# A change to a kernel

A Trainium2 kernel in raw Bass for eight cores. Each change is traced through the code before it is run; then its result is given, and at the end why.

## The inputs

From the reference program:

~~~python
kernel_name = 'mk_flamingo_gated_d2_seqx_r4_2a418d'
~~~

The reference program's inputs, by name, type and shape, before any split over the cores:

~~~text
x: float32 [8, 100, 256]
ctx_768: float32 [8, 361, 192]
mask_BxS2_bk0: bool [8, 361]
g_xattn: float32 [2]
g_ffn: float32 [2]
L0_xattn_Wq: float32 [256, 512]
L0_xattn_Wk: float32 [192, 512]
L0_xattn_Wv: float32 [192, 512]
L0_xattn_Wo: float32 [512, 256]
L0_xattn_bo: float32 [256]
L0_ffn_wf: float32 [256, 256]
L0_ffn_uf: float32 [256, 256]
L0_ffn_bf: float32 [256]
L0_ffn_wi: float32 [256, 256]
L0_ffn_ui: float32 [256, 256]
L0_ffn_bi: float32 [256]
L0_ffn_wc: float32 [256, 256]
L0_ffn_uc: float32 [256, 256]
L0_ffn_bc: float32 [256]
L0_ffn_wo: float32 [256, 256]
L0_ffn_uo: float32 [256, 256]
L0_ffn_bo: float32 [256]
L0_ffn_in_c: float32 [256]
L1_xattn_ln_x_g: float32 [192]
L1_xattn_ln_x_b: float32 [192]
L1_xattn_ln_l_g: float32 [256]
L1_xattn_ln_l_b: float32 [256]
L1_xattn_qn_g: float32 [64]
L1_xattn_kn_g: float32 [64]
L1_xattn_Wq: float32 [256, 256]
L1_xattn_Wkv: float32 [512, 192]
L1_xattn_Wlkv: float32 [512, 256]
L1_xattn_Wo: float32 [256, 256]
L1_xattn_bo: float32 [256]
L1_ffn_router_w: float32 [32, 256]
L1_ffn_router_bias: float32 [32]
L1_ffn_gate_w: float32 [32, 128, 256]
L1_ffn_up_w: float32 [32, 128, 256]
L1_ffn_down_w: float32 [32, 256, 128]
L1_ffn_sgate_w: float32 [512, 256]
L1_ffn_sup_w: float32 [512, 256]
L1_ffn_sdown_w: float32 [256, 512]
~~~

## The kernel

This version passes the check below. Parts that the changes do not touch are left out, as marked.

~~~python
import concourse.bass as bass
from concourse import mybir
from contextlib import ExitStack
NCORES = 8
NB = 8
S = 100
D = 256
KD = D // 128
C = 192
CR = C - 128
L = 361
LE = L + 1
LT = 3
LP = LT * 128
LR = L - 2 * 128
H0 = 8
H1 = 4
DH = 64
I0 = H0 * DH
I1 = H1 * DH
NK1 = LP + S
NE = 32
NSH = 4
GROUP = 4
NGROUPS = (NSH + NE) // GROUP
PART = GROUP * D
EARLY_GROUPS = 2
HALVES = 5
BIG = 1e30
HEADS0 = NB * H0
LNX_G, LNX_B, LNL_G, LNL_B, QN_G, KN_G, IN_C, BF, BI, BC = 0, 2, 4, 6, 8, 9, 10, 12, 14, 16
NCOLS = 18
WF_, WI_, WC_, OVER_CELL, WO_, UO_ = 0, 1, 2, 3, 6, 7
class Jobs:
# ... lines 35 to 40 left out
        for n, (key, kind) in enumerate(seq):
# ... lines 42 to 49 left out
    def bank(self, key):
        return self.banks[self.at[key]]
    def done(self, key):
        return self.at[key] + 1
    def emptied(self, key):
        return self.count[key]
    def before(self, key):
        at = self.at[key]
        same = [n for n in range(at) if self.banks[n] is self.banks[at]]
        return self.left[same[-1]] if same else None
def build(nc, x, consts_in, ctx, ctx_t, mask, rows, w0, wo0, wffn, wlat, wctx, wo1, wrt, wmoe, ident_in, out):
    F = mybir.dt.float32
    R = mybir.dt.float32r
    BF16 = mybir.dt.bfloat16
    ALU = mybir.AluOpType
    ACT = mybir.ActivationFunctionType
    AX = mybir.AxisListType
    with ExitStack() as stack, ExitStack() as early, ExitStack() as late:
        def sb(name, shape, dt=F, where=stack):
            return where.enter_context(nc.sbuf_tensor(name, shape, dt))
        def sem(name):
            return stack.enter_context(nc.semaphore(name))
        ident = sb("ident", [128, 128])
        ROWS = 4 + NE
        consts = sb("consts", [128, ROWS + NCOLS + NB])
        rowb, colv, ownb = consts[:, 0:ROWS], consts[:, ROWS:ROWS + NCOLS], consts[:, ROWS + NCOLS:ROWS + NCOLS + NB]
        gains = sb("gains", [128, 4])
        half_bias = sb("half_bias", [128, 4])
        qk_gain = sb("qk_gain", [128, 1])
        unit = sb("unit", [128, 1])
        nhalf = sb("nhalf", [128, 16])
        twos = sb("twos", [1, S])
        bo_row = sb("bo_row", [1, D])
        onesb = sb("onesb", [1, S], BF16)
        mask8 = sb("mask8", [1, L], mybir.dt.uint8)
        maskb = sb("maskb", [1, NK1], BF16)
        bob = sb("bob", [S, 2, D])
        X = sb("X", [S, NB, D])
        Xo = sb("Xo", [S, D])
        XN0 = sb("XN0", [S, 2, D])
        XN1 = sb("XN1", [S, 2, D])
        bn = sb("bn", [S, 6])
        MV = sb("MV", [S, 4, NB, 2])
        RS = sb("RS", [S, 4, NB])
        P = sb("P", [S, 3, 512])
        PTs = sb("PTs", [128, 2, 4 * S])
        nmax = sb("nmax", [S, HEADS0 + H1])
        esum = sb("esum", [S, HEADS0 + H1])
        spare = sb("spare", [128, 2, I0])
        osb = spare[0:S, :, :]
        inverse, inverse_t = spare[0:S, 0, :], spare[:, 1, 0:4 * S]
        oTh = sb("oTh", [128, 2, 4, S], R)
        oTl = sb("oTl", [128, 2, 4, S], R)
        WF = sb("WF", [128, 8, KD, D])
        xT2 = sb("xT2", [128, 2, KD, S])
        xT2o = sb("xT2o", [128, KD, S])
        cell2 = sb("cell2", [128, 2, KD, S])
        gate_fi = sb("gate_fi", [128, 2 * KD, S])
        gate_c = sb("gate_c", [128, KD, S])
        kept = sb("kept", [128, KD, S])
        entered = sb("entered", [128, KD, S])
        Wlat = sb("Wlat", [128, KD, 3 * I1])
        Wctx = sb("Wctx", [128, 2, 2 * I1])
        Wo1 = sb("Wo1", [128, KD, D])
        Wrt = sb("Wrt", [128, KD, NE])
        kT1 = sb("kT1", [128, KD, NK1])
        V1 = sb("V1", [128, LT + 1, I1])
        scratch = sb("scratch", [128, D])
        bnc = sb("bnc", [128, LT, 6])
        mvc = sb("mvc", [128, LT, 2])
        rstdc = sb("rstdc", [128, LT])
        ssk = sb("ssk", [128, LT * H1])
        rk = sb("rk", [128, LT * H1])
        def chunks(ap, k):
            return ap.rearrange("p (k n) -> p k n", k=k)
        w_raw = [sb(f"w_raw{i}", [128, 3 * PART]) for i in range(EARLY_GROUPS)]
        HALF = KD * I0 // 2
        raw_k, raw_v, raw_q = (w_raw[0][:, i * KD * I0:(i + 1) * KD * I0] for i in range(3))
        def half_of(slot, i):
            return chunks(slot[:, i * HALF:(i + 1) * HALF], KD)
        def in_slot1(lo, n, k):
            return chunks(w_raw[1][:, lo:lo + n], k)
        ctok = in_slot1(0, LT * C, LT)
        cval = in_slot1(LT * C, 2 * LP, 2)
        kraw = in_slot1(LT * C + 2 * LP, LT * I1, LT)
        ksq = in_slot1(LT * C + 2 * LP + LT * I1, LT * I1, LT)
        W0H = sb("W0H", [128, 3, KD, I0], R, early)
        Wq0L = sb("Wq0L", [128, KD, I0], R, early)
# ... lines 138 to 148 left out
        def in_parts(i):
            return [sb(f"{n}{i}", [128, KD, GROUP * 128], R, late) for n in ("wH", "wL")]
# ... lines 151 to 158 left out
        sqs = osb[:, 1, :]
        ssq = sb("ssq", [S, 2 * H1], F, late)
        rq = sb("rq", [S, 2 * H1], F, late)
        qkn = osb[:, 0, :]
        qT1 = sb("qT1", [128, KD, S], F, late)
        P1last = sb("P1last", [S, 512], F, late)
        PT1late = sb("PT1late", [128, 2, 4 * S], F, late)
        P1 = [P[:, h, :] for h in range(H1 - 1)] + [P1last[:, :]]
        PT1 = [PTs[:, h, :] for h in range(2)] + [PT1late[:, h, :] for h in range(2)]
        o1T = sb("o1T", [128, KD, S], F, late)
# ... lines 169 to 178 left out
        late.close()
        bank = [stack.enter_context(nc.psum_tensor(f"bank{i}", [128, 512], F)) for i in range(8)]
        SLOT = [0, 2, 3, 4, 1, 0, 2, 3, 4]
        def part(g, p):
            return w_raw[SLOT[g]][:, p * PART:(p + 1) * PART]
        names = ["ld_x", "ld_xrest", "ld_small", "ld_wv", "ld_wo", "ld_ctok", "ld_l1", "ld_wf", "ld_mask", "stored",
                 "init",
                 "link",
                 "plink",
                 "tanh_g", "whi", "zeroed", "biased", "k_split", "q_split", "wv_split", "wo_split", "ct_high", "ct_split",
                 "st0", "rs0", "xn0", "st1", "rs1", "xn1",
                 "j1", "e1a", "e1v", "h1",
                 "scored", "maxed", "expd", "ptd", "pt_a", "pt_v", "pvd", "recd", "normed", "oth", "otl",
                 "celld", "own_x", "own_t",
                 "cst", "crs", "cnd", "kss", "knd", "mask_set",
                 "hx_done", "thd", "st2", "rs2", "z2d", "ztd", "zt_a", "zt_v", "qkd", "vd", "sqd", "qss", "rqd", "qknd", "qtd", "vcd", "vc_a", "vc_v",
                 "qktd", "qt_a", "kt_a", "v_a", "scored1", "maxed1", "expd1", "ptd1", "pt1_a", "pt1_v", "pvd1", "ot_a", "wod1", "st3", "rs3", "y3d", "ytd", "yt_v", "yt_a",
                 "logd", "lsub", "lexp", "w_done",
                 "w_high", "w_low", "gate_d", "up_d", "sild", "hidd", "htd", "ht_a", "downd", "summed"]
        sems = {n: sem(n) for n in names}
        (ld_x, ld_xrest, ld_small, ld_wv, ld_wo, ld_ctok, ld_l1, ld_wf, ld_mask, stored, init, link, plink,
         tanh_g, whi, zeroed, biased, k_split, q_split, wv_split, wo_split, ct_high, ct_split, st0, rs0, xn0, st1, rs1, xn1, j1, e1a, e1v, h1,
         scored, maxed, expd, ptd, pt_a, pt_v, pvd, recd, normed, oth, otl, celld, own_x, own_t, cst, crs, cnd, kss, knd, mask_set,
         hx_done, thd, st2, rs2, z2d, ztd, zt_a, zt_v, qkd, vd, sqd, qss, rqd, qknd, qtd, vcd, vc_a, vc_v, qktd, qt_a, kt_a, v_a,
         scored1, maxed1, expd1, ptd1, pt1_a, pt1_v, pvd1, ot_a, wod1, st3, rs3, y3d, ytd, yt_v, yt_a,
         logd, lsub, lexp, w_done, w_high, w_low, gate_d, up_d, sild, hidd, htd, ht_a, downd, summed) = (sems[n] for n in names)
        ld_ct = [sem("ld_ct0"), sem("ld_ct1")]
        ld_wk = [sem("ld_wk0"), sem("ld_wk1")]
        ld_wq = [sem("ld_wq0"), sem("ld_wq1")]
        ld_we = [sem(f"ld_we{g}") for g in range(NGROUPS)]
        ld_wd = [sem(f"ld_wd{g}") for g in range(5, NGROUPS)]
        def around0(p, place):
            b, c = divmod(p, H0 // 2)
            n = b + 1
            first = [[("v", b, 2)], [("xt", n), ("wo", b - 1)], [("v", n, 0), ("x1", b - 1)], [("k", n, 1)]]
            if b % 2 == 0:
                second = [[("k", b, 2), ("q", b, 1)], [("k", b, 3), ("gc", b - 2)], [("k", n, 0), ("gf", b - 1)]]
            else:
                second = [[("k", b, 2), ("gc", b - 2)], [("k", b, 3), ("k", n, 0)], [("q", n, 0), ("gf", b - 1)]]
            if b == 0:
                first[1].append(second[1].pop(0))
# ... lines 220 to 230 left out
        FIRST0 = [("k", 0, 1), ("v", 0, 0), ("v", 0, 1)]
        AFTER0 = [("gc", NB - 2), ("kt", 0), ("kt", 1), ("wo", NB - 1), ("kt", 2)] + [(n, NB - 1) for n in ("x1", "gf", "gi", "gc")]
        def left_by(key):
            if key[0] == "v":
                return "dve" if key[2] == LT - 1 else "act"
            if key[0] in ("wo", "ct"):
                return "dve"
            return "act" if key[0] in ("ot", "x1", "gf", "gi", "gc", "kv", "kt") else "both"
        J1 = Jobs([bank[i] for i in (4, 5, 0, 1, 6)], [bank[1], bank[6], bank[0]], [bank[i] for i in (4, 5, 3)],
                  [(key, left_by(key)) for key in BEFORE0 + FIRST0 + [k for p in range(HEADS0 // 2) for i in range(2) for k in around0(p, i)] + AFTER0])
        SBANK = [bank[2], bank[3]]
        AHEAD = len(SBANK)
        SB1 = [bank[2], bank[3], bank[0], bank[1]]
        PB1 = [bank[4], bank[5], bank[6], bank[7]]
        ZT, YT = [bank[5], bank[7]], [bank[1], bank[3]]
        OB1, WB1 = [bank[2], bank[5]], [bank[0], bank[1], bank[3], bank[4]]
        GATE, UP, HT, TOTAL = [bank[4], bank[5]], [bank[6], bank[7]], [bank[0], bank[1]], bank[3]
        block = stack.enter_context(nc.Block())
        @block.sync
        def _(sp):
            def load_ct(b):
                s = b % 2
                if b >= 2:
                    sp.wait_ge(ct_split, b - 1)
                sp.dma_start(cT[:, s, :, :], chunks(ctx_t[b], KD)).then_inc(ld_ct[s], 16)
            def load_half(slot, g, i, done):
                sp.dma_start(slot[:, i * HALF:(i + 1) * HALF], w0[g, i]).then_inc(done[i], 16)
            def load_group(g):
                sp.dma_start(w_raw[SLOT[g]][:, :], wmoe[g, :, :]).then_inc(ld_we[g], 16)
            def load_down(g):
                sp.wait_ge(downd, g - 4)
                sp.dma_start(part(g, 2), wmoe[g, :, 2 * PART:3 * PART]).then_inc(ld_wd[g - 5], 16)
# ... lines 263 to 274 left out
            sp.dma_start(bob[:, 1, :], rows[2 * D:3 * D].partition_broadcast(S)).then_inc(ld_small, 16)
            sp.dma_start(bo_row[:, :], rows[D:2 * D].partition_broadcast(1)).then_inc(ld_small, 16)
            sp.dma_start(X[:, 2:NB, :], chunks(x[:, 2 * D:NB * D], NB - 2)).then_inc(ld_xrest, 16)
            load_ct(2)
# ... lines 279 to 291 left out
            for b in range(3, NB):
                load_ct(b)
            sp.wait_ge(j1, J1.done(("k", NB - 1, H0 // 2 - 1)))
            for g in range(1, 3):
                load_group(g)
            sp.wait_ge(j1, J1.done(("kt", LT - 1)))
            load_group(3)
            sp.wait_ge(vcd, LT)
            load_group(4)
            for g in range(5, NGROUPS):
# ... lines 302 to 311 left out
        def _(pool):
            chain = [0]
            def own_result(ins):
                chain[0] += 1
                ins.then_inc(plink, 1)
                pool.wait_ge(plink, chain[0])
            def power(dst, src, width):
                return pool.tensor_tensor(dst, src, nhalf[0:dst.shape[0], 0:width], ALU.pow)
            pool.memset(nhalf[:, :], -0.5).then_inc(init, 1)
            pool.memset(unit[:, :], 1.0).then_inc(init, 1)
            pool.memset(onesb[:, :], 1.0).then_inc(init, 1)
            pool.memset(twos[:, :], 2.0).then_inc(init, 1)
            def split_ct1():
                pool.wait_ge(ld_ct[1], 16)
                pool.wait_ge(ct_split, 1)
                own_result(pool.tensor_tensor(cTs[0][:, 1, :, :], cT[:, 1, :, :], unit[:, 0:1].unsqueeze(2).broadcast_to([128, 2, LE]), ALU.mult))
                pool.tensor_tensor(cTs[1][:, 1, :, :], cT[:, 1, :, :], cTs[0][:, 1, :, :].bitcast(F), ALU.subtract).then_inc(ct_split, 1)
            pool.wait_ge(init, 4)
            def power0(b):
                pool.wait_ge(st0, b + 1)
                power(RS[:, 0, b:b + 1], MV[:, 0, b, 1:2], 1).then_inc(rs0, 1)
            def power1(b):
                pool.wait_ge(st1, b + 1)
                power(RS[:, 1, b:b + 1], MV[:, 1, b, 1:2], 1).then_inc(rs1, 1)
# ... lines 336 to 350 left out
            def choose_x(b):
                pool.wait_ge(e1v, J1.emptied(("wo", b))[1])
                choose(Xo[:, :], X[:, b, :], b, own_x)
            def choose_t(b):
                pool.wait_ge(e1a, J1.emptied(("x1", b))[1])
                choose(xT2o[:, :, :], xT2[:, b % 2, :, :], b, own_t)
            power0(0)
# ... lines 358 to 374 left out
            for b in range(NB):
                ahead = b % 2 == 0 and b + 2 < NB
                if b:
                    power1(b - 1)
                if ahead and b:
                    power0(b + 2)
                if b == 1:
                    pool.wait_ge(cst, 1)
                    power(rstdc[:, :], mvc[:, :, 1], LT).then_inc(crs, 1)
                if ahead:
                    power0(b + 3)
                if b:
                    choose_x(b - 1)
                    choose_t(b - 1)
                if b == 2:
                    pool.wait_ge(ld_mask, 16)
                    pool.memset(maskb[:, L:LP], -BIG).then_inc(mask_set, 1)
                    pool.memset(maskb[:, LP:NK1], 0.0).then_inc(mask_set, 1)
                    pool.tensor_scalar(maskb[:, 0:L], mask8[:, :], BIG, -BIG, ALU.mult, ALU.add).then_inc(mask_set, 1)
                if b == NB - 1:
                    pool.wait_ge(kss, 1)
                    own_result(power(rk[:, :], ssk[:, :], LT * H1))
                    view = kraw.rearrange("p t (h d) -> p t h d", d=DH)
                    for i in range(LT):
                        pool.tensor_tensor(view[:, i, :, :], view[:, i, :, :],
                                           rk[:, i * H1:(i + 1) * H1].unsqueeze(2).broadcast_to([128, H1, DH]), ALU.mult).then_inc(knd, 1)
            power1(NB - 1)
            choose_x(NB - 1)
            choose_t(NB - 1)
            pool.wait_ge(st2, 1)
            power(RS[:, 2, 0:1], MV[:, 2, 0, 1:2], 1).then_inc(rs2, 1)
            for i in range(2):
                part = slice(i * H1, (i + 1) * H1)
                pool.wait_ge(qss, i + 1)
                power(rq[:, part], ssq[:, part], H1).then_inc(rqd, 1)
            pool.wait_ge(st3, 1)
            power(RS[:, 3, 0:1], MV[:, 3, 0, 1:2], 1).then_inc(rs3, 1)
        @block.tensor
        def _(pe):
            E1 = {"act": e1a, "dve": e1v}
            def empty(key):
                before = J1.before(key)
                if before:
                    pe.wait_ge(E1[before[0]], before[1])
            def emptied(key):
                eng, n = J1.emptied(key)
                pe.wait_ge(E1[eng], n)
            def product(dst, w, v, start, stop):
                pe.matmul(dst, w[0], v[0], start=start, stop=False)
                pe.matmul(dst, w[0], v[1], start=False, stop=False)
                return pe.matmul(dst, w[1], v[0], start=False, stop=stop)
            def pt_wait(g):
                pe.wait_ge(pt_v if g % 2 else pt_a, g // 2 + 1)
            def turn(g):
                pe.wait_ge(expd, g + 1)
                for i in range(LT):
                    m = pe.transpose(bank[4 + g % 2][:, i * S:(i + 1) * S], P[:, g % 3, i * 128:(i + 1) * 128], ident[0:S, 0:S])
                m.then_inc(ptd, 1)
# ... lines 433 to 459 left out
            def turn_rows(dst, src, n):
                for k in range(n):
                    m = pe.transpose(dst[:, k * S:(k + 1) * S], src[:, k * 128:(k + 1) * 128], ident[0:S, 0:S])
                return m
            def gates_of_cell(key):
                name, b = key
                g, dst = {"gf": WF_, "gi": WI_, "gc": WC_}[name], J1.bank(key)
                for i in range(KD):
                    for k in range(KD):
                        pe.matmul(dst[:, i * S:(i + 1) * S], WF[:, OVER_CELL + g, k, i * 128:(i + 1) * 128], cell2[:, b % 2, k, :],
                                  start=i == 0 and k == 0, stop=False)
            def gates_of_x(dst, b, g):
                for i in range(KD):
                    for k in range(KD):
                        m = pe.matmul(dst[:, i * S:(i + 1) * S], WF[:, g, k, i * 128:(i + 1) * 128], xT2[:, b % 2, k, :],
                                      start=False, stop=i == k == KD - 1)
                return m
# ... lines 477 to 486 left out
            def beside(key):
# ... lines 488 to 554 left out
                elif name == "kv":
                    if b == 0:
                        pe.wait_ge(ld_l1, 64)
                    emptied(("ct", b))
                    for k, r in ((0, 128), (1, CR)):
                        m = pe.matmul(dst[:, 0:I1], cval[0:r, k, b * 128:(b + 1) * 128], Wctx[0:r, k, 0:I1], start=k == 0, stop=k == 1)
# ... lines 561 to 565 left out
            def keep_busy(n):
                for i in range(n):
                    pe.matmul(bank[3][0:S, :], P[:, 0, 0:S], P[:, 1, :], start=True, stop=True)
            pe.wait_ge(zeroed, 1)
            keep_busy(5)
# ... lines 571 to 574 left out
            for key in FIRST0:
                beside(key)
            emptied(("k", 0, 0))
            emptied(("xt", 0))
            pe.wait_ge(init, 4)
            for p in range(HEADS0 // 2):
                turn(2 * p)
                turn(2 * p + 1)
                for key in around0(p, 0):
                    beside(key)
                if p + 1 < HEADS0 // 2:
                    score0(p + 1)
                values0(p)
                for key in around0(p, 1):
                    beside(key)
            def keep_warm(n, free):
                for i in range(n):
                    pe.matmul(free[0:S, :], ident[:, 0:S], WF[:, 0, :, :], start=True, stop=True)
            for key in AFTER0:
                if key == ("x1", NB - 1):
                    pt_wait(HEADS0 - 2)
                    pt_wait(HEADS0 - 1)
                    pe.wait_ge(expd, HEADS0)
                    pe.wait_ge(celld, NB)
                    for last in AFTER0[-3:]:
                        gates_of_cell(last)
                beside(key)
            pe.wait_ge(expd, HEADS0)
            hx = bank[2][0:S, 0:D]
            pe.matmul(hx, twos[:, :], bo_row[:, :], start=True, stop=False)
            pe.wait_ge(own_t, NB)
            for k in range(KD):
                pe.matmul(hx, xT2o[:, k, :], WF[:, WO_, k, :], start=False, stop=False)
            def mask_to(h):
                pe.matmul(SB1[h][0:S, 0:NK1], onesb[:, :], maskb[:, :], start=True, stop=False)
            def context_values(i):
                dst = (bank[6], bank[6], bank[7])[i][:, i % 2 * I1:(i % 2 + 1) * I1]
                for k, r in ((0, 128), (1, CR)):
                    m = pe.matmul(dst, cval[0:r, k, i * 128:(i + 1) * 128], Wctx[0:r, k, I1:2 * I1], start=k == 0, stop=k == 1)
                m.then_inc(vcd, 1)
            pe.wait_ge(celld, NB + 1)
            for k in range(KD):
                m = pe.matmul(hx, cell2[:, NB % 2, k, :], WF[:, UO_, k, :], start=False, stop=k == KD - 1)
            m.then_inc(hx_done, 1)
            context_values(0)
            context_values(1)
            pe.wait_ge(mask_set, 3)
            mask_to(2)
            mask_to(3)
            def turn_to(dsts, src):
                for k, dst in enumerate(dsts):
                    m = pe.transpose(dst[:, 0:S], src[:, k * 128:(k + 1) * 128], ident[0:S, 0:S])
                return m
            pe.wait_ge(z2d, 1)
            turn_to(ZT, zN).then_inc(ztd, 1)
            pe.wait_ge(thd, 1)
            mask_to(0)
            mask_to(1)
            pe.wait_ge(zt_v, 1)
            pe.wait_ge(zt_a, 1)
            def of_latents(dst, lo):
                for k in range(KD):
                    m = pe.matmul(dst[0:S, 0:I1], zT[:, k, :], Wlat[:, k, lo:lo + I1], start=k == 0, stop=k == KD - 1)
                return m
            pe.wait_ge(normed, NB)
            pt_wait(HEADS0 - 2)
            pt_wait(HEADS0 - 1)
            pe.wait_ge(vc_a, 1)
            of_latents(bank[4], I1).then_inc(qkd, 1)
            for i in range(KD):
                for k in range(KD):
                    m = pe.matmul(bank[6][:, i * S:(i + 1) * S], Wlat[:, k, i * 128:(i + 1) * 128], zT[:, k, :], start=k == 0, stop=k == KD - 1)
            m.then_inc(qtd, 1)
            of_latents(bank[7], 0).then_inc(qkd, 1)
            def score1(h, lo, n):
                o = DH * (h % 2)
                return pe.matmul(SB1[h][0:S, lo:lo + n], qT1[o:o + DH, h // 2, :], kT1[o:o + DH, h // 2, lo:lo + n], start=False, stop=lo > 0)
            pe.wait_ge(qt_a, 1)
            score1(0, 0, LP)
            score1(1, 0, LP)
            pe.wait_ge(qknd, 1)
            turn_rows(bank[4][:, I1:512], qkn[:, 0:I1], KD).then_inc(qktd, 1)
            score1(2, 0, LP)
            score1(3, 0, LP)
            pe.wait_ge(kt_a, 1)
            for h in range(H1):
                score1(h, LP, S).then_inc(scored1, 1)
            of_latents(bank[5], 2 * I1).then_inc(vd, 1)
            context_values(2)
            for h in range(H1):
                pe.wait_ge(expd1, h + 1)
                if h == 1:
                    pe.wait_ge(v_a, 1)
                if h == 3:
                    pe.wait_ge(vc_v, 1)
                for i in range(4):
                    m = pe.transpose(PB1[h][:, i * S:(i + 1) * S], P1[h][:, i * 128:(i + 1) * 128], ident[0:S, 0:S])
                m.then_inc(ptd1, 1)
            def values1(c, steps):
                for i in steps:
                    k = (128, 128, 128, S)[i]
                    for e in range(2):
                        h = 2 * c + e
                        m = pe.matmul(OB1[c][e * DH:(e + 1) * DH, 0:S], V1[0:k, i, h * DH:(h + 1) * DH], PT1[h][0:k, i * S:(i + 1) * S],
                                      start=i == 0, stop=i == 3)
                        if i == 3:
                            m.then_inc(pvd1, 1)
            def out1(c):
                pe.wait_ge(ot_a, c + 1)
                for h in (2 * c, 2 * c + 1):
                    o = DH * (h % 2)
                    pe.matmul(WB1[h][0:S, 0:D], o1T[o:o + DH, c, :], Wo1[o:o + DH, c, :], start=True, stop=True).then_inc(wod1, 1)
            pe.wait_ge(pt1_v, 1)
            pe.wait_ge(pt1_a, 1)
# ... lines 689 to 698 left out
            def by_experts(dst, g, p, k):
                n = (2 * g + p) % HALVES
                return product(dst[0:S, :], [t[:, k, :] for t in yT], [t[:, k, :] for t in (wH[n], wL[n])], k == 0, k == KD - 1)
            def gate(g):
                pe.wait_ge(w_low, 2 * g + 1)
                if g >= 2:
                    pe.wait_ge(sild, g - 1)
                for k in range(KD):
                    m = by_experts(GATE[g % 2], g, 0, k)
                m.then_inc(gate_d, 1)
            def up(g):
                pe.wait_ge(w_low, 2 * g + 2)
                if g >= 2:
                    pe.wait_ge(hidd, g - 1)
                for k in range(KD):
                    m = by_experts(UP[g % 2], g, 1, k)
                m.then_inc(up_d, 1)
            def turn_hidden(g):
                pe.wait_ge(hidd, g + 1)
                if g >= 2:
                    pe.wait_ge(ht_a, g - 1)
                for i in range(GROUP):
                    m = pe.transpose(HT[g % 2][:, i * S:(i + 1) * S], P[:, g % 2, i * 128:(i + 1) * 128], ident[0:S, 0:S])
                m.then_inc(htd, 1)
            def down(g):
                w = part(g, 2)
                if g >= 5:
                    pe.wait_ge(ld_wd[g - 5], 16)
                pe.wait_ge(ht_a, g + 1)
                for i in range(GROUP):
                    m = pe.matmul(TOTAL[0:S, 0:D], PTs[:, g % 2, i * S:(i + 1) * S], w[:, i * D:(i + 1) * D],
                                  start=g == i == 0, stop=g == NGROUPS - 1 and i == GROUP - 1)
                m.then_inc(downd, 1)
# ... lines 732 to 755 left out
        def _(act):
            def job(key):
                act.wait_ge(j1, J1.done(key))
            def copy(dst, src, scale=1.0):
                return act.activation(dst, src, ACT.Copy, scale=scale)
            def high(dst, src):
                act.activation(dst, src, ACT.Copy).then_inc(whi, 1)
            def high_half(g, slot, i, loaded):
                act.wait_ge(loaded[i], 16)
                high(W0H[:, g, :, i * 256:(i + 1) * 256], half_of(slot, i))
            def high_ct(b):
                s = b % 2
                act.wait_ge(ld_ct[s], 16 * (b // 2 + 1))
                act.wait_ge(j1, J1.done(("k", b - 2, H0 // 2 - 1)))
                copy(cTs[0][:, s, :, :], cT[:, s, :, :]).then_inc(ct_high, 1)
            def exps(g):
                act.wait_ge(maxed, g + 1)
                if g >= 3:
                    act.wait_ge(ptd, g - 2)
                act.activation(P[:, g % 3, 0:L], SBANK[g % AHEAD][0:S, 0:L], ACT.Exp, bias=nmax[:, g:g + 1],
                               accum_out=esum[:, g:g + 1]).then_inc(expd, 1)
            def turned(g):
                act.wait_ge(ptd, g + 1)
                if g >= 2:
                    act.wait_ge(pvd, g - 1)
                copy(PTs[:, g % 2, 0:LT * S], bank[4 + g % 2][:, 0:LT * S]).then_inc(pt_a, 1)
            def out_high(b):
                act.wait_ge(normed, b + 1)
                copy(oTh[:, b % 2, :, :], chunks(oT0[:, :], 4)).then_inc(oth, 1)
            def beside(key):
                name, b = key[0:2]
                s = b % 2
                src = J1.bank(key)
                if left_by(key) == "dve":
                    return
                job(key)
                if name == "xt":
                    copy(xnT0[0][:, :, :], chunks(src[:, 0:4 * S], KD)).then_inc(h1, 1)
                elif name == "x1":
                    if b >= 2:
                        act.wait_ge(own_t, b - 1)
                    copy(xT2[:, s, :, :], chunks(src[:, 0:KD * S], KD), 2.0).then_inc(e1a, 1)
                elif name == "k":
                    if key[2] == 0 and b >= 2:
                        act.wait_ge(scored, H0 * (b - 1))
                    copy(kT0[0][:, s, key[2], :], src[:, 0:LE]).then_inc(h1, 1)
                elif name == "v":
                    if key[2] == 0 and b >= 2:
                        act.wait_ge(pvd, H0 * (b - 1))
                    copy(v0[:, s, key[2], :], src[:, :]).then_inc(e1a, 1)
                elif name == "q":
                    i = key[2] * 2
                    copy(qT0[0][:, b // 2 % 2, i:i + 2, :], chunks(src[:, 0:4 * S], 2), DH ** -0.5).then_inc(h1, 1)
                elif name == "ot":
                    copy(inverse_t[:, :], src[:, 0:4 * S]).then_inc(e1a, 1)
                elif name == "gf":
                    if b == 0:
                        act.wait_ge(biased, 1)
                    for i in range(KD):
                        m = act.activation(gate_fi[:, i, :], src[:, i * S:(i + 1) * S], ACT.Tanh, bias=half_bias[:, i:i + 1], scale=0.25)
                    m.then_inc(e1a, 1)
                elif name == "gi":
                    for i in range(KD):
                        m = act.activation(gate_fi[:, KD + i, :], src[:, i * S:(i + 1) * S], ACT.Tanh, bias=half_bias[:, KD + i:KD + i + 1], scale=0.25)
                    m.then_inc(e1a, 1)
                elif name == "gc":
                    for i in range(KD):
                        m = act.activation(gate_c[:, i, :], src[:, i * S:(i + 1) * S], ACT.Tanh, bias=colv[:, BC + i:BC + i + 1], scale=0.5)
                    m.then_inc(e1a, 1)
                elif name == "kv":
                    copy(kraw[:, b, :], src[:, 0:I1])
                    act.activation(ksq[:, b, :], src[:, 0:I1], ACT.Square).then_inc(e1a, 1)
                elif name == "kt":
                    copy(kT1[:, :, b * 128:(b + 1) * 128], chunks(src[:, 0:D], KD)).then_inc(e1a, 1)
            act.wait_ge(ld_ct[0], 16)
            high(cTs[0][:, 0, :, :], cT[:, 0, :, :])
# ... lines 832 to 846 left out
            def weights_high(n):
                g, p = divmod(n, 2)
                act.wait_ge(ld_we[g], 16)
                if n >= HALVES:
                    before = n - HALVES
                    act.wait_ge(up_d if before % 2 else gate_d, before // 2 + 1)
                copy(wH[n % HALVES][:, :, :], chunks(part(g, p), KD)).then_inc(w_high, 1)
# ... lines 854 to 876 left out
            for key in AFTER0:
                beside(key)
                if key == ("kt", LT - 1):
                    weights_high(3)
                    weights_high(4)
            act.wait_ge(hx_done, 1)
            act.activation(th[:, :], bank[2][0:S, 0:D], ACT.Tanh, scale=0.5).then_inc(thd, 1)
            act.wait_ge(vcd, 2)
            copy(V1[:, 0:2, :], chunks(bank[6][:, :], 2)).then_inc(vc_a, 1)
            act.wait_ge(ztd, 1)
            act.activation(zT[:, 1, :], ZT[1][:, 0:S], ACT.Identity, bias=colv[:, LNL_B + 1:LNL_B + 2],
                           scale=colv[:, LNL_G + 1:LNL_G + 2]).then_inc(zt_a, 1)
            act.wait_ge(qkd, 1)
            act.activation(sqs[:, 0:I1], bank[4][0:S, 0:I1], ACT.Square).then_inc(sqd, 1)
            act.wait_ge(qtd, 1)
            act.activation(qT1[:, :, :], chunks(bank[6][:, 0:KD * S], KD), ACT.Identity, scale=qk_gain[:, 0:1]).then_inc(qt_a, 1)
            act.wait_ge(qkd, 2)
            act.activation(sqs[:, I1:2 * I1], bank[7][0:S, 0:I1], ACT.Square).then_inc(sqd, 1)
            act.wait_ge(qktd, 1)
            copy(kT1[:, :, LP:NK1], chunks(bank[4][:, I1:I1 + KD * S], KD)).then_inc(kt_a, 1)
            def exps1(h):
                g = HEADS0 + h
                act.wait_ge(maxed1, h + 1)
                act.activation(P1[h][:, 0:NK1], SB1[h][0:S, 0:NK1], ACT.Exp, bias=nmax[:, g:g + 1], scale=rq[:, H1 + h:H1 + h + 1],
                               accum_out=esum[:, g:g + 1]).then_inc(expd1, 1)
            exps1(0)
            act.wait_ge(vd, 1)
            copy(V1[0:S, LT, :], bank[5][0:S, 0:I1]).then_inc(v_a, 1)
            for h in range(1, H1):
                exps1(h)
# ... lines 907 to 916 left out
            def gated(g):
                act.wait_ge(gate_d, g + 1)
                if g >= 2:
                    act.wait_ge(hidd, g - 1)
                act.activation(sil[0:S, g % 2, :], GATE[g % 2][0:S, :], ACT.Silu).then_inc(sild, 1)
            def hidden_turned(g):
                act.wait_ge(htd, g + 1)
                if g >= 2:
                    act.wait_ge(downd, g - 1)
                copy(PTs[:, g % 2, :], HT[g % 2][:, 0:GROUP * S]).then_inc(ht_a, 1)
# ... lines 927 to 938 left out
        def _(dve):
            chain = [0]
            def own_result(ins):
                chain[0] += 1
                ins.then_inc(link, 1)
                dve.wait_ge(link, chain[0])
            def job(key):
                dve.wait_ge(j1, J1.done(key))
            def stats(src, p, b, done):
                mv = MV[:, p, b, :]
                own_result(dve.bn_stats(bn[:, :], src))
                own_result(dve.bn_aggr(mv, bn[:, :]))
                if p == 2:
                    dve.tensor_scalar(mv[:, 1:2], mv[:, 1:2], 1.0 + 1e-5, 1e-10, ALU.mult, ALU.add).then_inc(done, 1)
                else:
                    dve.tensor_scalar(mv[:, 1:2], mv[:, 1:2], 1e-5, None, ALU.add).then_inc(done, 1)
            def standardise(dst, src, p, b):
                return dve.tensor_scalar(dst, src, MV[:, p, b, 0:1], RS[:, p, b:b + 1], ALU.subtract, ALU.mult)
            def low(key, dst, src, hi):
                dve.wait_ge(h1, J1.high[key])
                return dve.tensor_tensor(dst, src, hi.bitcast(F), ALU.subtract)
            def low_part(dst, src, hi, n, done):
                dve.wait_ge(whi, n)
                dve.tensor_tensor(dst, src, hi.bitcast(F), ALU.subtract).then_inc(done, 1)
            dve.memset(P[:, :, :], 0.0).then_inc(zeroed, 1)
            def low_half_k(i, n):
                cols = slice(i * 256, (i + 1) * 256)
                src = half_of(raw_k, i)
                dve.wait_ge(whi, n)
                dve.tensor_tensor(Wkv0L[:, 0, cols], src[:, 0, :], W0H[:, 0, 0, cols].bitcast(F), ALU.subtract)
                dve.tensor_tensor(W0H[CR:128, 0, 1, cols], src[CR:128, 1, :], W0H[CR:128, 0, 1, cols].bitcast(F), ALU.subtract).then_inc(k_split, 1)
            def low_half_q(i, n):
                cols = slice(i * 256, (i + 1) * 256)
                low_part(Wq0L[:, :, cols], half_of(raw_q, i), W0H[:, 2, :, cols], n, q_split)
            def low_ct(b):
                s = b % 2
                dve.wait_ge(ct_high, b - 1)
                dve.wait_ge(ct_split, b)
                dve.tensor_tensor(cTs[1][:, s, :, :], cT[:, s, :, :], cTs[0][:, s, :, :].bitcast(F), ALU.subtract).then_inc(ct_split, 1)
            def put_bias(b):
                dve.wait_ge(xn0, b + 1)
                own_result(dve.tensor_tensor(X[:, b, :], X[:, b, :], bob[:, 0, :], ALU.add))
            def standardise_next(n):
                dve.wait_ge(rs0, n + 1)
                standardise(XN0[:, n % 2, :], X[:, n, :], 0, n).then_inc(xn0, 1)
            def maximum(g):
                dve.wait_ge(scored, g + 1)
                dve.tensor_reduce(nmax[:, g:g + 1], SBANK[g % AHEAD][0:S, 0:L], AX.X, ALU.max, negate=True).then_inc(maxed, 1)
            def turned(g):
                dve.wait_ge(ptd, g + 1)
                if g >= 2:
                    dve.wait_ge(pvd, g - 1)
                dve.tensor_copy(PTs[:, g % 2, 0:LT * S], bank[4 + g % 2][:, 0:LT * S]).then_inc(pt_v, 1)
            def sums_inverted(b):
                g0 = b * H0
                dve.wait_ge(expd, g0 + H0)
                own_result(dve.reciprocal(esum[:, g0:g0 + H0], esum[:, g0:g0 + H0]))
                dve.tensor_copy(inverse[:, :].rearrange("p (h d) -> p h d", d=DH),
                                esum[:, g0:g0 + H0].unsqueeze(2).broadcast_to([S, H0, DH])).then_inc(recd, 1)
            def beside(key):
                name, b = key[0:2]
                s = b % 2
                src = J1.bank(key)
                if left_by(key) == "act":
                    return
                if name == "xt":
                    low(key, xnT0[1][:, :, :], chunks(src[:, 0:4 * S], KD), xnT0[0][:, :, :]).then_inc(e1v, 1)
                elif name == "k":
                    c = key[2]
                    low(key, kT0[1][:, s, c, :], src[:, 0:LE], kT0[0][:, s, c, :]).then_inc(e1v, 1)
                elif name == "v":
                    job(key)
                    dve.tensor_copy(v0[0:LR, s, LT - 1, :], src[0:LR, :]).then_inc(e1v, 1)
                elif name == "q":
                    i = key[2] * 2
                    dve.wait_ge(h1, J1.high[key])
                    dve.scalar_tensor_tensor(out=qT0[1][:, b // 2 % 2, i:i + 2, :].rearrange("p k n -> p (k n)"), in0=src[:, 0:4 * S],
                                             scalar=DH ** -0.5, in1=qT0[0][:, b // 2 % 2, i:i + 2, :].bitcast(F).rearrange("p k n -> p (k n)"),
                                             op0=ALU.mult, op1=ALU.subtract).then_inc(e1v, 1)
                elif name == "wo":
                    job(key)
                    dve.scalar_tensor_tensor(out=X[:, b, :], in0=src[0:S, 0:D], scalar=gains[0:S, 0:1], in1=X[:, b, :],
                                             op0=ALU.mult, op1=ALU.add).then_inc(e1v, 1)
                    dve.wait_ge(e1v, J1.emptied(key)[1])
                elif name == "ct":
                    job(key)
                    for k, r in ((0, 128), (1, CR)):
                        m = dve.tensor_scalar(cval[0:r, k, b * 128:(b + 1) * 128], src[0:r, k * 128:(k + 1) * 128],
                                              colv[0:r, LNX_G + k:LNX_G + k + 1], colv[0:r, LNX_B + k:LNX_B + k + 1], ALU.mult, ALU.add)
                    m.then_inc(e1v, 1)
            def normalise(b):
                dve.wait_ge(e1a, J1.emptied(("ot", b))[1])
                dve.wait_ge(pvd, (b + 1) * H0)
                dve.tensor_tensor(oT0[:, :], bank[7][:, 0:4 * S], inverse_t[:, :], ALU.mult).then_inc(normed, 1)
            def out_low(b):
                dve.wait_ge(normed, b + 1)
                dve.wait_ge(oth, b + 1)
                dve.tensor_tensor(oTl[:, b % 2, :, :], chunks(oT0[:, :], 4), oTh[:, b % 2, :, :].bitcast(F), ALU.subtract).then_inc(otl, 1)
            def new_cell(t):
                s = t % 2
                dve.wait_ge(e1a, J1.emptied(("gc", t))[1])
                dve.wait_ge(celld, t + 1)
                dve.scalar_tensor_tensor(out=kept[:, :, :], in0=gate_fi[:, 0:KD, :], scalar=1.0, in1=cell2[:, s, :, :], op0=ALU.add, op1=ALU.mult)
                own_result(dve.scalar_tensor_tensor(out=entered[:, :, :], in0=gate_fi[:, KD:2 * KD, :], scalar=1.0, in1=gate_c[:, :, :],
                                                    op0=ALU.add, op1=ALU.mult))
                dve.scalar_tensor_tensor(out=cell2[:, 1 - s, :, :], in0=kept[:, :, :], scalar=0.5, in1=entered[:, :, :],
                                         op0=ALU.mult, op1=ALU.add).then_inc(celld, 1)
            def x1_norm(b):
                dve.wait_ge(rs1, b + 1)
                standardise(XN1[:, b % 2, :], X[:, b, :], 1, b).then_inc(xn1, 1)
            def weights_low(n):
                g, p = divmod(n, 2)
                dve.wait_ge(w_high, n + 1)
                dve.tensor_tensor(wL[n % HALVES][:, :, :], chunks(part(g, p), KD), wH[n % HALVES][:, :, :].bitcast(F), ALU.subtract).then_inc(w_low, 1)
            dve.wait_ge(ld_x, 32)
            for b in range(2):
                stats(X[:, b, :], 0, b, st0)
            for b in range(2):
                dve.wait_ge(rs0, b + 1)
# ... lines 1058 to 1068 left out
            for key in FIRST0[1:]:
                beside(key)
            for p in range(HEADS0 // 2):
                b, c = divmod(p, H0 // 2)
                ahead = b % 2 == 0 and b + 2 < NB
# ... lines 1074 to 1118 left out
                if c == 2 and b == NB - 1:
                    dve.wait_ge(e1a, J1.emptied(("kv", LT - 1))[1])
                    own_result(dve.tensor_reduce(ssk[:, :], ksq.rearrange("p t (h d) -> p t h d", d=DH), AX.X, ALU.add))
                    dve.tensor_scalar(ssk[:, :], ssk[:, :], 1.0 / DH, 1e-16, ALU.mult, ALU.max).then_inc(kss, 1)
                if ahead and c in ((1, 3) if b == 0 else (1, 2)):
                    n = b + (2 if c == 1 else 3)
# ... lines 1125 to 1140 left out
                    weights_low(c - 1)
            normalise(NB - 1)
            out_low(NB - 1)
            for key in AFTER0:
                if key == ("wo", NB - 1):
                    new_cell(NB - 2)
                if key == ("x1", NB - 1):
                    stats(X[:, NB - 1, :], 1, NB - 1, st1)
                    x1_norm(NB - 1)
                beside(key)
            dve.wait_ge(own_t, NB)
            weights_low(3)
            new_cell(NB - 1)
            weights_low(4)
            dve.wait_ge(own_x, NB)
            dve.wait_ge(thd, 1)
            dve.memset(P1last[:, NK1:512], 0.0)
            own_result(dve.scalar_tensor_tensor(out=Xo[:, :], in0=th[:, :], scalar=gains[0:S, 2:3], in1=Xo[:, :], op0=ALU.mult, op1=ALU.add))
            stats(Xo[:, :], 2, 0, st2)
            dve.wait_ge(rs2, 1)
            standardise(zN[:, :], Xo[:, :], 2, 0).then_inc(z2d, 1)
            dve.wait_ge(z2d, 1)
            own_result(dve.tensor_tensor(Xo[:, :], Xo[:, :], bob[:, 1, :], ALU.add))
            dve.wait_ge(ztd, 1)
            dve.tensor_scalar(zT[:, 0, :], ZT[0][:, 0:S], colv[:, LNL_G:LNL_G + 1], colv[:, LNL_B:LNL_B + 1], ALU.mult, ALU.add).then_inc(zt_v, 1)
            heads = dict(d=DH)
            def square_sums(i):
                part = slice(i * H1, (i + 1) * H1)
                dve.wait_ge(sqd, i + 1)
                own_result(dve.tensor_reduce(ssq[:, part], sqs[:, i * I1:(i + 1) * I1].rearrange("p (h d) -> p h d", **heads), AX.X, ALU.add))
                dve.tensor_scalar(ssq[:, part], ssq[:, part], 1.0 / DH, 1e-16, ALU.mult, ALU.max).then_inc(qss, 1)
            square_sums(0)
            dve.wait_ge(rqd, 1)
            dve.wait_ge(qkd, 1)
            dve.tensor_tensor(qkn[:, 0:I1].rearrange("p (h d) -> p h d", **heads), bank[4][0:S, 0:I1].rearrange("p (h d) -> p h d", **heads),
                              rq[:, 0:H1].unsqueeze(2).broadcast_to([S, H1, DH]), ALU.mult).then_inc(qknd, 1)
            square_sums(1)
            dve.wait_ge(rqd, 2)
            for h in range(H1):
                g = HEADS0 + h
                dve.wait_ge(scored1, h + 1)
                own_result(dve.tensor_reduce(nmax[:, g:g + 1], SB1[h][0:S, 0:NK1], AX.X, ALU.max, negate=True))
                dve.tensor_tensor(nmax[:, g:g + 1], nmax[:, g:g + 1], rq[:, H1 + h:H1 + h + 1], ALU.mult).then_inc(maxed1, 1)
            dve.wait_ge(ptd1, 1)
            dve.tensor_copy(PT1[0], PB1[0][:, 0:4 * S]).then_inc(pt1_v, 1)
            dve.wait_ge(vcd, LT)
            dve.tensor_copy(V1[:, 2, :], bank[7][:, 0:I1]).then_inc(vc_v, 1)
            dve.wait_ge(expd1, H1)
            own_result(dve.reciprocal(esum[:, HEADS0:HEADS0 + H1], esum[:, HEADS0:HEADS0 + H1]))
            own_result(dve.tensor_scalar(esum[:, HEADS0:HEADS0 + H1], esum[:, HEADS0:HEADS0 + H1], gains[0:S, 1:2], None, ALU.mult))
            dve.wait_ge(ptd1, 4)
            dve.tensor_copy(PT1[3], PB1[3][:, 0:4 * S]).then_inc(pt1_v, 1)
            for h in range(H1):
                dve.wait_ge(wod1, h + 1)
                own_result(dve.scalar_tensor_tensor(out=Xo[:, :], in0=WB1[h][0:S, 0:D], scalar=esum[:, HEADS0 + h:HEADS0 + h + 1], in1=Xo[:, :],
                                                    op0=ALU.mult, op1=ALU.add))
            stats(Xo[:, :], 3, 0, st3)
# ... lines 1198 to 1247 left out
def kernel(**inputs):
# ... lines 1249 to 1252 left out
    def pad(v):
        return np.concatenate([v, np.zeros(128 * KD - v.shape[0], v.dtype)]).reshape(KD, 128)
    def twice(w):
        return np.concatenate([w, w[128:]])
    def by_group(w):
        return w.reshape(NGROUPS, GROUP, 128, KD, 128).transpose(0, 4, 3, 1, 2).reshape(NGROUPS, 128, PART)
# ... lines 1259 to 1262 left out
    cols = np.concatenate([pad(a["L1_xattn_ln_x_g"]), pad(a["L1_xattn_ln_x_b"]), pad(a["L1_xattn_ln_l_g"]), pad(a["L1_xattn_ln_l_b"]),
                           np.tile(a["L1_xattn_qn_g"], 2)[None], np.tile(a["L1_xattn_kn_g"], 2)[None], pad(a["L0_ffn_in_c"]),
                           pad(a["L0_ffn_bf"]), pad(a["L0_ffn_bi"]), pad(a["L0_ffn_bc"])])
    def by_partition(w):
        return w.reshape(-1, 128, w.shape[1]).transpose(1, 0, 2).reshape(128, -1)
    def halves(w):
        return np.stack([by_partition(w[:, i * 256:(i + 1) * 256]) for i in range(2)])
    def for_all(v):
        return np.repeat(v[None, :], 128, 0)
# ... lines 1272 to 1295 left out
    aps = {k[3:]: nc.dram_tensor(k, v.shape, mybir.dt.from_np(v.dtype), kind="ExternalInput").ap() for k, v in feeds[0].items()}
    out = nc.dram_tensor("out_0", (S, D), mybir.dt.float32, kind="ExternalOutput").ap()
# ... lines 1298 to 1301 left out
~~~

## The check

Each version is built for the chip and then run in the instruction-level simulator with its race detector on. The run must end, and the outputs must be finite and agree with the reference within bounds. A version can fail by a data race, a semaphore race, a deadlock, NaN or inf, wrong values, a read of memory that it has not written, or a refusal by the build. The simulator fills memory that was never written with NaN and refuses most reads of bytes that still belong to an earlier tile.

## Change 1, to the kernel above

~~~diff
--- before.py
+++ after.py
@@ -82,7 +82,7 @@
         bo_row = sb("bo_row", [1, D])
         onesb = sb("onesb", [1, S], BF16)
         mask8 = sb("mask8", [1, L], mybir.dt.uint8)
-        maskb = sb("maskb", [1, NK1], BF16)
+        maskb = sb("maskb", [1, LP], BF16)
         bob = sb("bob", [S, 2, D])
         X = sb("X", [S, NB, D])
         Xo = sb("Xo", [S, D])
@@ -94,6 +94,7 @@
         P = sb("P", [S, 3, 512])
         PTs = sb("PTs", [128, 2, 4 * S])
         nmax = sb("nmax", [S, HEADS0 + H1])
+        cmax = sb("cmax", [S, 4])
         esum = sb("esum", [S, HEADS0 + H1])
         spare = sb("spare", [128, 2, I0])
         osb = spare[0:S, :, :]
@@ -191,7 +192,7 @@
                  "scored", "maxed", "expd", "ptd", "pt_a", "pt_v", "pvd", "recd", "normed", "oth", "otl",
                  "celld", "own_x", "own_t",
                  "cst", "crs", "cnd", "kss", "knd", "mask_set",
-                 "hx_done", "thd", "st2", "rs2", "z2d", "ztd", "zt_a", "zt_v", "qkd", "vd", "sqd", "qss", "rqd", "qknd", "qtd", "vcd", "vc_a", "vc_v",
+                 "hx_done", "thd", "st2", "rs2", "z2d", "ztd", "zt_a", "zt_v", "qkd", "vd", "scored_c", "maxed_c", "sqd", "qss", "rqd", "qknd", "qtd", "vcd", "vc_a", "vc_v",
                  "qktd", "qt_a", "kt_a", "v_a", "scored1", "maxed1", "expd1", "ptd1", "pt1_a", "pt1_v", "pvd1", "ot_a", "wod1", "st3", "rs3", "y3d", "ytd", "yt_v", "yt_a",
                  "logd", "lsub", "lexp", "w_done",
                  "w_high", "w_low", "gate_d", "up_d", "sild", "hidd", "htd", "ht_a", "downd", "summed"]
@@ -199,7 +200,7 @@
         (ld_x, ld_xrest, ld_small, ld_wv, ld_wo, ld_ctok, ld_l1, ld_wf, ld_mask, stored, init, link, plink,
          tanh_g, whi, zeroed, biased, k_split, q_split, wv_split, wo_split, ct_high, ct_split, st0, rs0, xn0, st1, rs1, xn1, j1, e1a, e1v, h1,
          scored, maxed, expd, ptd, pt_a, pt_v, pvd, recd, normed, oth, otl, celld, own_x, own_t, cst, crs, cnd, kss, knd, mask_set,
-         hx_done, thd, st2, rs2, z2d, ztd, zt_a, zt_v, qkd, vd, sqd, qss, rqd, qknd, qtd, vcd, vc_a, vc_v, qktd, qt_a, kt_a, v_a,
+         hx_done, thd, st2, rs2, z2d, ztd, zt_a, zt_v, qkd, vd, scored_c, maxed_c, sqd, qss, rqd, qknd, qtd, vcd, vc_a, vc_v, qktd, qt_a, kt_a, v_a,
          scored1, maxed1, expd1, ptd1, pt1_a, pt1_v, pvd1, ot_a, wod1, st3, rs3, y3d, ytd, yt_v, yt_a,
          logd, lsub, lexp, w_done, w_high, w_low, gate_d, up_d, sild, hidd, htd, ht_a, downd, summed) = (sems[n] for n in names)
         ld_ct = [sem("ld_ct0"), sem("ld_ct1")]
@@ -389,7 +390,6 @@
                 if b == 2:
                     pool.wait_ge(ld_mask, 16)
                     pool.memset(maskb[:, L:LP], -BIG).then_inc(mask_set, 1)
-                    pool.memset(maskb[:, LP:NK1], 0.0).then_inc(mask_set, 1)
                     pool.tensor_scalar(maskb[:, 0:L], mask8[:, :], BIG, -BIG, ALU.mult, ALU.add).then_inc(mask_set, 1)
                 if b == NB - 1:
                     pool.wait_ge(kss, 1)
@@ -590,6 +590,7 @@
             def keep_warm(n, free):
                 for i in range(n):
                     pe.matmul(free[0:S, :], ident[:, 0:S], WF[:, 0, :, :], start=True, stop=True)
+            hx = bank[2][0:S, 0:D]
             for key in AFTER0:
                 if key == ("x1", NB - 1):
                     pt_wait(HEADS0 - 2)
@@ -599,14 +600,13 @@
                     for last in AFTER0[-3:]:
                         gates_of_cell(last)
                 beside(key)
-            pe.wait_ge(expd, HEADS0)
-            hx = bank[2][0:S, 0:D]
-            pe.matmul(hx, twos[:, :], bo_row[:, :], start=True, stop=False)
+                if key == ("x1", NB - 1):
+                    pe.matmul(hx, twos[:, :], bo_row[:, :], start=True, stop=False)
             pe.wait_ge(own_t, NB)
             for k in range(KD):
                 pe.matmul(hx, xT2o[:, k, :], WF[:, WO_, k, :], start=False, stop=False)
             def mask_to(h):
-                pe.matmul(SB1[h][0:S, 0:NK1], onesb[:, :], maskb[:, :], start=True, stop=False)
+                pe.matmul(SB1[h][0:S, 0:LP], onesb[:, :], maskb[:, :], start=True, stop=False)
             def context_values(i):
                 dst = (bank[6], bank[6], bank[7])[i][:, i % 2 * I1:(i % 2 + 1) * I1]
                 for k, r in ((0, 128), (1, CR)):
@@ -618,7 +618,7 @@
             m.then_inc(hx_done, 1)
             context_values(0)
             context_values(1)
-            pe.wait_ge(mask_set, 3)
+            pe.wait_ge(mask_set, 2)
             mask_to(2)
             mask_to(3)
             def turn_to(dsts, src):
@@ -648,16 +648,18 @@
             of_latents(bank[7], 0).then_inc(qkd, 1)
             def score1(h, lo, n):
                 o = DH * (h % 2)
-                return pe.matmul(SB1[h][0:S, lo:lo + n], qT1[o:o + DH, h // 2, :], kT1[o:o + DH, h // 2, lo:lo + n], start=False, stop=lo > 0)
+                return pe.matmul(SB1[h][0:S, lo:lo + n], qT1[o:o + DH, h // 2, :], kT1[o:o + DH, h // 2, lo:lo + n], start=lo > 0, stop=True)
             pe.wait_ge(qt_a, 1)
-            score1(0, 0, LP)
-            score1(1, 0, LP)
+            score1(0, 0, LP).then_inc(scored_c, 1)
+            score1(1, 0, LP).then_inc(scored_c, 1)
             pe.wait_ge(qknd, 1)
             turn_rows(bank[4][:, I1:512], qkn[:, 0:I1], KD).then_inc(qktd, 1)
             score1(2, 0, LP)
             score1(3, 0, LP)
             pe.wait_ge(kt_a, 1)
-            for h in range(H1):
+            for h in (2, 3, 0, 1):
+                if h < 2:
+                    pe.wait_ge(maxed_c, h + 1)
                 score1(h, LP, S).then_inc(scored1, 1)
             of_latents(bank[5], 2 * I1).then_inc(vd, 1)
             context_values(2)
@@ -1036,9 +1038,10 @@
                 dve.tensor_tensor(oTl[:, b % 2, :, :], chunks(oT0[:, :], 4), oTh[:, b % 2, :, :].bitcast(F), ALU.subtract).then_inc(otl, 1)
             def new_cell(t):
                 s = t % 2
-                dve.wait_ge(e1a, J1.emptied(("gc", t))[1])
+                dve.wait_ge(e1a, J1.emptied(("gf", t))[1])
                 dve.wait_ge(celld, t + 1)
                 dve.scalar_tensor_tensor(out=kept[:, :, :], in0=gate_fi[:, 0:KD, :], scalar=1.0, in1=cell2[:, s, :, :], op0=ALU.add, op1=ALU.mult)
+                dve.wait_ge(e1a, J1.emptied(("gc", t))[1])
                 own_result(dve.scalar_tensor_tensor(out=entered[:, :, :], in0=gate_fi[:, KD:2 * KD, :], scalar=1.0, in1=gate_c[:, :, :],
                                                     op0=ALU.add, op1=ALU.mult))
                 dve.scalar_tensor_tensor(out=cell2[:, 1 - s, :, :], in0=kept[:, :, :], scalar=0.5, in1=entered[:, :, :],
@@ -1153,8 +1156,8 @@
             new_cell(NB - 1)
             weights_low(4)
             dve.wait_ge(own_x, NB)
+            dve.memset(P1last[:, NK1:512], 0.0)
             dve.wait_ge(thd, 1)
-            dve.memset(P1last[:, NK1:512], 0.0)
             own_result(dve.scalar_tensor_tensor(out=Xo[:, :], in0=th[:, :], scalar=gains[0:S, 2:3], in1=Xo[:, :], op0=ALU.mult, op1=ALU.add))
             stats(Xo[:, :], 2, 0, st2)
             dve.wait_ge(rs2, 1)
@@ -1175,10 +1178,20 @@
             dve.tensor_tensor(qkn[:, 0:I1].rearrange("p (h d) -> p h d", **heads), bank[4][0:S, 0:I1].rearrange("p (h d) -> p h d", **heads),
                               rq[:, 0:H1].unsqueeze(2).broadcast_to([S, H1, DH]), ALU.mult).then_inc(qknd, 1)
             square_sums(1)
+            for h in range(2):
+                dve.wait_ge(scored_c, h + 1)
+                dve.tensor_reduce(cmax[:, 2 * h:2 * h + 1], SB1[h][0:S, 0:LP], AX.X, ALU.max, negate=True).then_inc(maxed_c, 1)
             dve.wait_ge(rqd, 2)
-            for h in range(H1):
+            dve.wait_ge(maxed_c, 2)
+            for h in range(2):
                 g = HEADS0 + h
-                dve.wait_ge(scored1, h + 1)
+                dve.wait_ge(scored1, H1 // 2 + h + 1)
+                own_result(dve.tensor_reduce(cmax[:, 2 * h + 1:2 * h + 2], SB1[h][0:S, LP:NK1], AX.X, ALU.max, negate=True))
+                dve.tensor_scalar(nmax[:, g:g + 1], cmax[:, 2 * h:2 * h + 1], cmax[:, 2 * h + 1:2 * h + 2], rq[:, H1 + h:H1 + h + 1],
+                                  ALU.min, ALU.mult).then_inc(maxed1, 1)
+            for h in range(2, H1):
+                g = HEADS0 + h
+                dve.wait_ge(scored1, h - 1)
                 own_result(dve.tensor_reduce(nmax[:, g:g + 1], SB1[h][0:S, 0:NK1], AX.X, ALU.max, negate=True))
                 dve.tensor_tensor(nmax[:, g:g + 1], nmax[:, g:g + 1], rq[:, H1 + h:H1 + h + 1], ALU.mult).then_inc(maxed1, 1)
             dve.wait_ge(ptd1, 1)
~~~

### Trace

1. The hunks, in order.
 - `maskb` shrinks from `[1, NK1]` (484 columns) to `[1, LP]` (384).
 - `cmax [S, 4]` is new in SBUF.
 - Semaphores `scored_c`, `maxed_c` enter both the name list and the unpacking.
 - Pool drops the memset of `maskb[:, LP:NK1]`.
 - PE issues the first `hx` matmul (bank 2) inside the `AFTER0` loop after `("x1", 7)`; a `wait_ge(expd, HEADS0)` goes.
 - `mask_to` covers columns 0:384; the wait on `mask_set` becomes 2.
 - `score1` uses `start=lo > 0, stop=True`; heads 0 and 1 increment `scored_c`; the tails run in order 2, 3, 0, 1, with waits on `maxed_c`.
 - `new_cell` waits for `gf` first and `gc` later.
 - The `P1last` memset moves ahead of the `thd` wait.
 - DVE takes maxima of heads 0 and 1 in two pieces, and the `scored1` thresholds change.

2. Names, space and operands. Both lists place `scored_c, maxed_c` between `vd` and `sqd`, so the unpacking lines up. `maskb` loses 200 bytes per partition and `cmax` adds 16, so growth is not a concern. The semaphore total is about 130, below the 256 on the core, of which some are reserved.

3. Does the mask still have all its bytes before its first read? Pool writes `maskb[:, L:LP]` and `maskb[:, 0:L]`, one increment each, and PE waits `mask_set` 2. The union is 0:384, exactly the moving operand of `mask_to`. Closed.

4. Is `hx` started too early in bank 2? At the key `("x1", 7)` the loop already runs `pe.wait_ge(expd, HEADS0)` before `beside(key)`, and the new matmul follows. `exps(g)` itself waits `maxed` g+1, so both the DVE and the ACT reads of the score banks are finished. `J1` uses banks 0, 1, 3, 4, 5 and 6, so `gf`, `gi` and `gc` of batch 7 do not touch bank 2. `twos` is covered by PE's `wait_ge(init, 4)`. The `bo_row` load's wait and the inside of `beside` are partly left out; nothing printed in the `gf`/`gi`/`gc` jobs of batch 7 supplies that load order. The printed `keep_warm` has no printed call in the loop. The group then stays open in bank 2 until `UO_`, and the next start there is `mask_to(0)`, after `thd`.

5. Does the tail's `start=True` destroy the context scores? For head 0 the bank gets: mask, start, columns 0:384; score, start off, same columns, so it accumulates; tail, start, columns 384:484. By the Trainium skill's page on PSUM, a starting matmul clears written-bits over the bank and the written quadrants but no data, and unwritten columns stay readable. No later matmul adds to the context scores in 0:384, so the cleared bits are harmless. The tail overwrites, matching the earlier zero mask plus score. Partitions 0:100 touch all four quadrants in every one of these writes. Finding: values are unchanged.

6. Do PE and DVE collide on banks 2 and 3? The order for head 0: PE writes context, `scored_c`=1; DVE reduces bank 2, `maxed_c`=1; PE waits 1 and writes the tail, third `scored1`. Meanwhile PE writes bank 4 (`turn_rows`) and banks 0 and 1 (heads 2 and 3), none of which DVE reads then. For head 1 the wait is `maxed_c` 2 on bank 3. While DVE reads bank 2's tail after `scored1` 3, PE may be writing bank 3; DVE opens bank 3 only at 4. Increments are attached to the matmul and to the reduce, so they signal completion.

7. Do the `scored1` thresholds match the new order? The increments are: head 2 at 1, head 3 at 2, head 0 at 3, head 1 at 4. DVE waits `H1 // 2 + h + 1`, giving 3 and 4 for heads 0 and 1, and `h - 1`, giving 1 and 2 for heads 2 and 3. All agree. `maxed1` rises in order 0, 1, 2, 3, as `exps1(h)` waits. ACT reads bank 2 after `maxed1` 1, when DVE has left it for banks 3, 0, 1.

8. Is there a cycle? DVE issues `qknd`, then `square_sums(1)`, which needs `sqd` 2 from ACT, which needs `qkd` 2, issued by PE before any score. Then it waits `scored_c`, for which PE needs only `qt_a`. PE waits `qknd`, then `kt_a`, then `maxed_c`. ACT reaches `kt_a` after `qktd`, which follows `qknd`. Pool gives `rqd` 2 from `qss` 2, issued before the `scored_c` waits. DVE's waits on `scored1` 3 and 4 come after both `maxed_c` increments. Every arrow points backward; no cycle.

9. Are the maxima right and legally formed? With `negate=True`, `cmax[:, 2h]` is −max of context and `cmax[:, 2h+1]` −max of latents; `min` gives minus the overall maximum, and `mult` by `rq` the same bias as before. The first piece is guarded by `dve.wait_ge(maxed_c, 2)`, the second by `own_result`, `rq` by `rqd` 2. All three operands of the `tensor_scalar` are SBUF at partition 0, and both pointer scalars are fp32, which the Trainium skill's VectorE page asks to share a dtype.

10. Does `new_cell` read a gate early? `kept` needs only `gate_fi[:, 0:KD]`, written by the `gf` job with its `e1a` increment on the last slice. `entered` needs `gi` and `gc`, and its wait remains just ahead of it. `e1a` has ACT as its only incrementer. `cell2[:, s]` is covered by `celld` t+1. `kept` is read by the third operation, after `entered` has signalled through `own_result`; the VectorE page reports that one intervening operation, or a semaphore, removes the stale read. For t = 0, 3 and 7 the sequence is the same.

11. Could the moved memset overwrite bytes of an early tensor still in use, since `P1last` belongs to `late`? Before it, DVE has passed `new_cell(7)`, which waits for ACT's `gc` 7. That ACT job waits `j1` from PE's last `AFTER0` job; PE matmuls complete in program order, so every score and value product reading early weights is finished. ACT's own earlier work precedes that increment on a FIFO engine. Pool's last printed chooses are covered by `own_t` and `own_x` 8. DVE's early products were consumed by PE, except `oT0`, which ACT and DVE read in `out_high` and `out_low`. What remains of `thd`'s guard is the `hx` group, which reads `xT2o`, `cell2`, `WF`, `bo_row` and `twos`, all on `stack`. The left-out `late` allocations are separate tensors. Closed by `dve.wait_ge(e1a, J1.emptied(("gc", t))[1])` at t = 7.

12. Remaining neighbours. `context_values(2)` rewrites bank 7 only after `kt_a`, which ACT issues after squaring bank 7. `values1` and `out1`, writing banks 2 and 0, depend on exponentials that follow all the new reads. No fault was found. The riskiest new access is PE's tail write into bank 2 beside DVE's context reduction, closed by `pe.wait_ge(maxed_c, h + 1)`. The forecast is a pass, with residual doubt in the left-out load waits and in `beside`.

Verdict before the run: it passes the check (chance of passing: 88 in 100).

### Result

The version passed the check. It also gave the right result on a Trainium2 chip.

## Why change 1 passed

A near version failed with a data race:

~~~text
PsumBankConflict: PSUM bank conflict (core 0): PE WRITE(bank2) and the earlier DVE READ(bank2) both use PSUM bank 2, partitions 0-31, and nothing orders them: the earlier instruction is DVE instruction #339 and engine PE is only synchronized with DVE instructions through #336.
Prior Instruction I-3820 : DVE TensorReduce wait:S[scored_c]>=1 out=[dt.float32@cmax_set:[[4, 100], [1, 1]]] in=[dt.float32@bank2_set:[[512, 100], [1, 384]]] op=AluOpType.max axis=AxisListType.X negate=True 
[cut]
~~~

From that version to this one (the hunks that bear on the fault; 2 others are left out):

~~~diff
--- before.py
+++ after.py
@@ -658,5 +658,7 @@
             score1(3, 0, LP)
             pe.wait_ge(kt_a, 1)
-            for h in range(H1):
+            for h in (2, 3, 0, 1):
+                if h < 2:
+                    pe.wait_ge(maxed_c, h + 1)
                 score1(h, LP, S).then_inc(scored1, 1)
             of_latents(bank[5], 2 * I1).then_inc(vd, 1)
@@ -1179,10 +1181,10 @@
             for h in range(2):
                 dve.wait_ge(scored_c, h + 1)
-                m = dve.tensor_reduce(cmax[:, 2 * h:2 * h + 1], SB1[h][0:S, 0:LP], AX.X, ALU.max, negate=True)
-            own_result(m)
+                dve.tensor_reduce(cmax[:, 2 * h:2 * h + 1], SB1[h][0:S, 0:LP], AX.X, ALU.max, negate=True).then_inc(maxed_c, 1)
             dve.wait_ge(rqd, 2)
+            dve.wait_ge(maxed_c, 2)
             for h in range(2):
                 g = HEADS0 + h
-                dve.wait_ge(scored1, h + 1)
+                dve.wait_ge(scored1, H1 // 2 + h + 1)
                 own_result(dve.tensor_reduce(cmax[:, 2 * h + 1:2 * h + 2], SB1[h][0:S, LP:NK1], AX.X, ALU.max, negate=True))
                 dve.tensor_scalar(nmax[:, g:g + 1], cmax[:, 2 * h:2 * h + 1], cmax[:, 2 * h + 1:2 * h + 2], rq[:, H1 + h:H1 + h + 1],
@@ -1190,5 +1192,5 @@
             for h in range(2, H1):
                 g = HEADS0 + h
-                dve.wait_ge(scored1, h + 1)
+                dve.wait_ge(scored1, h - 1)
                 own_result(dve.tensor_reduce(nmax[:, g:g + 1], SB1[h][0:S, 0:NK1], AX.X, ALU.max, negate=True))
                 dve.tensor_tensor(nmax[:, g:g + 1], nmax[:, g:g + 1], rq[:, H1 + h:H1 + h + 1], ALU.mult).then_inc(maxed1, 1)
~~~

The easiest place to break is bank 2 (head 0) and bank 3 (head 1): PE writes the latent tail into columns 384:484 of the bank whose columns 0:384 DVE is reducing. Disjoint columns do not help; the PSUM page says two engines on one bank and quadrant collide whatever the columns, and the message applies that rule.

Here `tensor_reduce(...).then_inc(maxed_c, 1)` signals each read's completion, and PE runs `pe.wait_ge(maxed_c, h + 1)` before the tails of heads 0 and 1. Heads 2 and 3 go first, in banks 0 and 1, so DVE's waits become `scored1` 3 and 4 for heads 0 and 1, and 1 and 2 for heads 2 and 3.

The near version wrote tails in the order `range(H1)` after `kt_a` alone, and only `own_result(m)` followed the reductions, on DVE's private `link`. Its message shows that gap: PE's bank 2 write against DVE #339, the TensorReduce waiting `scored_c` 1 with 384 columns. PE was synchronized through #336, likely the `qknd` multiply: `square_sums(1)` adds two instructions before the reduction. The printed part of the message names bank 2 only; the near version's code leaves bank 3 (head 1) exposed in the same way.

The two starts in one bank are also sound: the second clears bits, not data, and nothing adds to the context scores in 0:384 afterwards.

The trace in hindsight. The forecast was right. Step 6 decided it, by following bank 2 through `scored_c`, the reduction, `maxed_c` and the tail, with step 7 recounting the thresholds. Step 12 has one phrase that names too few banks: "`values1` and `out1`, writing banks 2 and 0". `OB1` gives banks 2 and 5, and `WB1` gives banks 0, 1, 3 and 4; the ordering conclusion still holds, because `values1` follows `pt1_v`, which DVE issues after all its maxima. The pass settles, for the simulator, the doubts left in steps 4 and 12 about the `bo_row` load and `beside`. Step 11 rested partly on left-out `late` allocations, and step 10 on the left-out first `celld` increment.

To carry over. When a reduction is moved ahead of a later matmul into other columns of the same PSUM bank, check that the matmul's engine waits for that read's own completion, and that reordered increments still match each consumer's threshold.
